# A change to a kernel

A Trainium2 kernel in raw Bass. Each change is traced through the code before it is run; then its result is given, and at the end why.

## The inputs

From the reference program:

~~~python
kernel_name = 'mk_gnn_resnorm_d1_gnn_r8_b42399'
_drawn_inputs = setup_inputs
def setup_inputs(seed: int=0):
    np.random.seed(seed)
    _w = jnp.asarray
    def _rec_inputs():
        import jax
        import jax.numpy as jnp
        _gk = jax.random.key(seed)
        x = -0.000202 + 1 * jax.random.normal(jax.random.fold_in(_gk, 1), (12500, 128), jnp.float32)
        _s = jax.random.randint(jax.random.fold_in(_gk, 2), (200000,), 0, 12500, jnp.int32)
        _d = jax.random.randint(jax.random.fold_in(_gk, 3), (200000,), 0, 12500, jnp.int32)
        _loop = jnp.arange(12500, dtype=jnp.int32)
        src = jnp.concatenate([_s, _d, _loop])
        dst = jnp.concatenate([_d, _s, _loop])
        _o = jnp.argsort(dst, stable=True)
        src = src[_o]
        dst = dst[_o]
        return (x, src, dst)
    x, src, dst = _rec_inputs()
    def _L0_gnn_setup():
        import jax, jax.numpy as jnp
        import numpy as np
        N_NODES = 6250
        N_EDGES = 100000
        IN_FEAT = 128
        OUT_FEAT = 128
        key = jax.random.key(seed)
        ks = jax.random.split(key, 9)
        s = 1.0 / np.sqrt(IN_FEAT)
        return {'x': jax.random.normal(ks[0], (N_NODES, IN_FEAT), dtype=jnp.float32), 'src': jax.random.randint(ks[1], (N_EDGES,), 0, N_NODES), 'dst': jax.random.randint(ks[2], (N_EDGES,), 0, N_NODES), 'W1': jax.random.uniform(ks[3], (IN_FEAT, OUT_FEAT), jnp.float32, -s, s), 'b1': jax.random.uniform(ks[4], (OUT_FEAT,), jnp.float32, -s, s), 'W2': jax.random.uniform(ks[5], (OUT_FEAT, 1), jnp.float32, -s, s), 'b2': jax.random.uniform(ks[6], (1,), jnp.float32, -s, s), 'W4': jax.random.uniform(ks[7], (IN_FEAT, OUT_FEAT), jnp.float32, -s, s), 'b4': jax.random.uniform(ks[8], (OUT_FEAT,), jnp.float32, -s, s)}
    _L0_gnn_all = _L0_gnn_setup()
    _L0_gnn_in = {k: v for k, v in _L0_gnn_all.items() if k in ('W1', 'b1', 'W2', 'b2', 'W4', 'b4')}
    del _L0_gnn_all
    return {'x': x, 'src': src, 'dst': dst, 'L0_gnn_W1': _L0_gnn_in['W1'], 'L0_gnn_b1': _L0_gnn_in['b1'], 'L0_gnn_W2': _L0_gnn_in['W2'], 'L0_gnn_b2': _L0_gnn_in['b2'], 'L0_gnn_W4': _L0_gnn_in['W4'], 'L0_gnn_b4': _L0_gnn_in['b4']}
def setup_inputs(seed=0):
    import zlib
    import numpy as np
    out = dict(_drawn_inputs(seed))
    spreads = {}
    factors = {'L0_gnn_b1': 26.638}
    for name, (base, spread) in spreads.items():
        noise = np.random.default_rng([zlib.crc32(name.encode()), seed]).standard_normal(out[name].shape)
        drawn = base * np.exp(spread * noise) if base else spread * noise
        out[name] = jnp.asarray(drawn.astype(out[name].dtype))
    for name, factor in factors.items():
        out[name] = (out[name] * factor).astype(out[name].dtype)
    return out
~~~

## The kernel

This version passes the check below. Parts that the changes do not touch are left out, as marked.

~~~python
import concourse.bass as bass
from concourse import mybir
from contextlib import ExitStack
FP32 = mybir.dt.float32
BF16 = mybir.dt.bfloat16
I32 = mybir.dt.int32
ALU = mybir.AluOpType
ACT = mybir.ActivationFunctionType
AX = mybir.AxisListType
P = 128
F = 128
EPS = 1e-5
ROUND = 12582912.0
BT = 7
NB = 4
K = BT * NB
CHUNK = K * P
BATCH = BT * P
NEAR = 42
WK = 3 * NEAR
SW = F + 2
RB = 6
SB = 3
SLOTS = 4
DB = 2
HELD = 21
EVERY = 5
EARLY = 3
FULL = CHUNK + 102
PART = CHUNK - BATCH + 76
BITS = 7
FIELD = 256
NONE = FIELD - 1
HELD_ROW = 96
ROWS_AT = HELD - 5
SRC_AT = ROWS_AT - 5
PACE = {10: 12, 13: 18, 16: 24}
PAIRS = (BT + 1) // 2
# ... lines 39 to 45 stand in the diff
class Sizes:
    def __init__(self, nodes, edges):
        self.nodes, self.edges = nodes, edges
        self.starts = [0]
        while edges - self.starts[-1] >= self.length(len(self.starts) - 1):
            self.starts.append(self.starts[-1] + self.length(len(self.starts) - 1))
        self.chunks = len(self.starts) - 1
        self.batches = self.chunks * NB
        self.left = edges - self.starts[-1]
        assert 0 < self.left <= 2 * P
        self.tail_tiles = -(-self.left // P)
        self.held_chunks = [c for c in range(self.chunks) if self.is_held(c)]
        assert len(self.held_chunks) == HELD
        others = [c for c in range(self.chunks) if not self.is_held(c)]
        self.tail_row = len(others)
        assert self.tail_row < HELD_ROW
# ... lines 62 to 64 left out
        self.tiles = self.rows * K
# ... lines 66 to 69 left out
        self.tp = max(n for n in range(1, P + 1) if nodes % (n * GT) == 0)
        self.each = nodes // self.tp
        self.groups = self.each // GT
        self.held = [c * NB for c in self.held_chunks]
        assert min(b - a for a, b in zip([0] + self.held, self.held)) >= PAIRS * STEPS and self.groups > 16
# ... lines 75 to 78 left out
    def length(c):
        return BATCH + PART if Sizes.is_held(c) else FULL
class Chain:
    def __init__(self, eng, sem, before):
        self.eng, self.sem, self.count = eng, sem, before
    def __call__(self, ins):
        ins.then_inc(self.sem, 1)
        self.count = self.count + 1
        self.eng.wait_ge(self.sem, self.count)
# ... lines 88 to 90 left out
def build(nc, x, src, dst, W1, b1, W2, b2, W4, b4, x_cols, x_turned, held_src, src_rows, dst_rows_in, firsts, out):
    z = Sizes(x.shape[0], src.shape[0])
    with ExitStack() as ctx:
        def sb(name, shape, dt=FP32):
            return ctx.enter_context(nc.sbuf_tensor(name, shape, dt))
        def ps(name, shape, dt=FP32):
            return ctx.enter_context(nc.psum_tensor(name, shape, dt))
        def sem(name):
            return ctx.enter_context(nc.semaphore(name))
# ... lines 100 to 103 left out
        rel_of = nc.dram_tensor("rel_of", (z.rows, CHUNK), BF16, kind="Internal").ap()
        near_of = nc.dram_tensor("near_of", (z.rows, NB), FP32, kind="Internal").ap()
# ... lines 106 to 119 left out
        before = sb("before", [P, P])
        lists = sb("lists", [P, z.tiles + z.tiles // 2], I32)
        src_at = lists[:, 0:z.tiles]
        rel = lists[:, z.tiles:z.tiles + z.tiles // 2].bitcast(BF16)
        held_at = sb("held_at", [P, HELD * BT], I32)
        near_all = sb("near_all", [P, z.rows * NB])
        near_row = sb("near_row", [P, z.rows * NB], I32)
        neg_ids = sb("neg_ids", [P, z.rows * NB])
        base_i = sb("base_i", [P, z.chunks], I32)
        base_f = sb("base_f", [P, z.chunks])
        step = sb("step", [P, z.chunks])
        first_i = sb("first_i", [P, z.chunks], I32)
        row_base = sb("row_base", [P, 1])
        row_first = sb("row_first", [P, 1])
        row_gap = sb("row_gap", [P, 1])
        row_end = sb("row_end", [P, 1])
        row_cap = sb("row_cap", [P, 1])
        row_last = sb("row_last", [P, 1])
        is_tail = sb("is_tail", [P, 1])
        end_at = sb("end_at", [P, 3])
        near_lin = sb("near_lin", [P, NB])
        last_lin = sb("last_lin", [P, NB])
        held_ends = sb("held_ends", [P, 2])
# ... lines 143 to 148 stand in the diff
        gath = arena[:, :].rearrange("p (t f) -> p t f", f=2 * F)
        held_x = sb("held_x", [P, HELD * BT, F])
        held_u = sb("held_u", [P, BT, F])
        held_xT = sb("held_xT", [P, 2, P])
        dst_rows = sb("dst_rows", [P, 2, DB * BATCH], BF16)
        parts = sb("parts", [P, 2 * NB, F], BF16)
        away = sb("away", [P, 2, BATCH], BF16)
        hot_ne = sb("hot_ne", [P, 2, BATCH], BF16)
        edge_rows = sb("edge_rows", [P, SB * BT * (P + SW)])
        hot_en = edge_rows[:, 0:SB * BT * P].rearrange("p (s t n) -> p s t n", s=SB, t=BT)
        diff = sb("diff", [P, BT, F])
        logit = sb("logit", [P, 2, BT])
        scaled_x = edge_rows[:, SB * BT * P:].rearrange("p (s t f) -> p s t f", s=SB, t=BT)
        window = sb("window", [P, 3, F])
        winT = sb("winT", [P, 2, P])
# ... lines 164 to 168 left out
        sums = sb("sums", [P, SW])
# ... lines 170 to 176 left out
        bits = sb("bits", [P, 1], I32)
        square = sb("square", [P, 1])
        rstd = sb("rstd", [P, 1])
        yout = sb("yout", [P, 2, F])
        spare_row = sb("spare_row", [P, 1])
        flag_f = sb("flag_f", [P, 1])
        flag = sb("flag", [P, 1], I32)
        taken = [0]
        def in_arena(n):
            lo = taken[0]
            taken[0] = lo + n
            assert taken[0] <= RB * BT * 2 * F
            return arena[:, lo:lo + n]
        loops_out = in_arena(FULL).bitcast(I32)
        group_cols = in_arena(COLS * GT * z.tp).rearrange("p (s t n) -> p s t n", s=COLS, t=GT)
        group_u = in_arena(STAGES * GT * F).rearrange("p (s t f) -> p s t f", s=STAGES, t=GT)
# ... lines 193 to 203 stand in the diff
        g_src = in_arena(1).bitcast(I32)
        g_dst = in_arena(1).bitcast(I32)
        g_xs = in_arena(F)
        g_xd = in_arena(F)
        g_theta = in_arena(F)
        g_thetaT = in_arena(P)
        g_hidden = in_arena(P)
        g_wgt = in_arena(1)
        g_dst_f = in_arena(1)
        g_same = in_arena(P)
        g_earlier = in_arena(P)
        g_dup = in_arena(1)
        g_shift = in_arena(1)
        g_to_f = in_arena(1)
        g_to = in_arena(1).bitcast(I32)
        g_terms = in_arena(F + 1)
        g_rows = in_arena(F + 1)
        g_acc = in_arena(F + 1)
        g_x = in_arena(F)
# ... lines 223 to 229 stand in the diff
        ps_hid = ps("ps_hid", [P, 512])
        ps_col = ps_log[:, P:2 * P]
        turns = [ps_sum, ps_win]
        def ps_sums(c):
            return turns[c % 2][:, 0:SW]
# ... lines 235 to 242 stand in the diff
            lo = (g % 2) * BT
            return ps_log[:, lo:lo + tiles_of(g)]
        const_in = sem("const_in")
        w_in = sem("w_in")
        iota_done = sem("iota_done")
        const_chain = sem("const_chain")
        const_done = sem("const_done")
        held_src_in = sems("held_src_in", 2)
        rows_in = sem("rows_in")
        first_in = sem("first_in")
        base_chain = sem("base_chain")
        base_ready = sem("base_ready")
        rows_link = sem("rows_link")
        rows_read = sem("rows_read")
        near_lin_ready = sem("near_lin_ready")
        near_of_out = sem("near_of_out")
        near_in = sem("near_in")
# ... lines 260 to 266 stand in the diff
        lists_ready = sem("lists_ready")
        group_in = sems("group_in", COLS)
        turned = sem("turned")
        turn_copied = sem("turn_copied")
        table_out = sems("table_out", STAGES)
        window_in = sems("window_in", 3)
        win_ready = sem("win_ready")
        own_ready = sem("own_ready")
        win_read = sem("win_read")
        high_ready = sem("high_ready")
        rest_ready = sem("rest_ready")
        mid_ready = sem("mid_ready")
        low_ready = sem("low_ready")
        parts_out = sems("parts_out", 2)
        parts_in = sems("parts_in", 2 * NB)
# ... lines 282 to 335 left out
        def chunk_of(g):
            return min(g // NB, last_chunk)
        def chunk_and_place(g):
            return chunk_of(g), g - chunk_of(g) * NB
        def row_and_place(g):
            return (z.tail_row, 0) if g == z.batches else (z.row[g // NB], g % NB)
        def near_no(g):
            r, j = row_and_place(g)
            return r * NB + j
# ... lines 345 to 347 left out
        def end_of(c):
            return all_batches if c == last_chunk else (c + 1) * NB
# ... lines 350 to 353 left out
        place = {g: n for n, g in enumerate(ringed)}
        def slot_of(g):
            return (place[g] % RB) * BT
        def landed(g):
            return 16 * (BT * (place[g] // RB) + tiles_of(g))
        def held_step(g):
            for h, at in enumerate(z.held):
                n = g - (z.held[h - 1] + 1 if h else 0)
                if g < at:
# ... lines 363 to 370 left out
        R, W = z.rows, FULL
        held_rows = slice(HELD_ROW, HELD_ROW + HELD)
        def place_bases(dve):
            v = nc.vector
            link = Chain(dve, base_chain, 0)
# ... lines 376 to 380 left out
            link(v.tensor_tensor(step[:, 1:c], base_f[:, 0:c - 1], base_f[:, 1:c], ALU.subtract))
        def place_rows(dve):
            v = nc.vector
            link = Chain(dve, rows_link, 0)
            v.memset(extremes[:, :], 0.0)
            v.memset(none[:, :], NONE)
            v.tensor_scalar(is_tail[:, :], row_no[:, :], float(z.tail_row), None, ALU.is_equal)
            link(v.tensor_scalar(row_end[:, :], row_no[:, :], float(HELD_ROW), float(BATCH + PART - FULL),
                                 ALU.is_ge, ALU.mult))
            link(v.tensor_scalar(row_end[:, :], row_end[:, :], float(FULL), None, ALU.add))
            link(v.scalar_tensor_tensor(row_end[:, :], is_tail[:, :], float(z.left - FULL), row_end[:, :],
                                        ALU.mult, ALU.add))
            v.tensor_scalar(row_cap[:, :], is_tail[:, :], float(z.tail_tiles * P - CHUNK), float(CHUNK),
                            ALU.mult, ALU.add)
            link(v.tensor_scalar(row_last[:, :], is_tail[:, :], P - 1.0, None, ALU.add))
            dve.wait_ge(rows_in, 16 * 2)
# ... lines 397 to 409 stand in the diff
                                   ALU.add, ALU.subtract)
            link(v.tensor_scalar(held_field[held_rows, :], row_dst[held_rows, 0:BATCH], row_base[held_rows, :], None,
# ... lines 412 to 437 stand in the diff
            dve.wait_ge(near_lin_ready, 1)
            for n, at in enumerate((0, P, CHUNK - P)):
                v.tensor_scalar(end_at[0:R, n:n + 1], row_end[0:R, :], float(at), None, ALU.subtract)
            link(v.tensor_copy(last_lin[0:R, NB - 1:NB], extremes[0:R, 5:6]))
            for n in range(3):
                at = v.tensor_scalar(beyond[0:R, n, :], ps_col[0:R, :], end_at[0:R, n:n + 1], None, ALU.is_ge)
            link(at)
# ... lines 445 to 459 stand in the diff
                              ps_turn[n % 4][:, 0:GT * R].rearrange("p (t r) -> p t r", t=GT))\
# ... lines 461 to 471 stand in the diff
            v.tensor_scalar(near_row[:, :], near_all[:, :], 3.0, None, ALU.mult).then_inc(near_ready, 1)
            v.tensor_scalar(neg_ids[:, :], near_all[:, :], node_no[:, :], -1.0, ALU.add, ALU.mult)\
                .then_inc(near_ready, 1)
        def in_table(a, k):
            return a.rearrange("(p i) f -> p i f", i=z.each)[:, k * GT:(k + 1) * GT, :]
        def load_group(sp, k):
            s = k % COLS
            sp.dma_start(group_cols[:, s, :, :], x_turned[:, k * GT:(k + 1) * GT, :]).then_inc(group_in[s], 16)
        def copy_x(sp, k):
            each = z.nodes // z.groups
            sp.dma_start(table[k * each:(k + 1) * each, F:2 * F], x[k * each:(k + 1) * each, :]).then_inc(x_copied, 16)
        def project_group(pe, k):
            s, bank = k % COLS, ps_group[k % BANKS]
            pe.wait_ge(group_in[s], 16 * (k // COLS + 1))
            wait(pe, turn_copied, k - BANKS + 1)
            for t in range(GT):
                last = nc.tensor.matmul(bank[0:z.tp, t, :], group_cols[:, s, t, :], w14[:, 0:F],
                                        start=True, stop=True)
            last.then_inc(turned, 1)
        def copy_group(act, k):
# ... lines 492 to 495 left out
            nc.scalar.copy(group_u[0:z.tp, s, :, :], ps_group[k % BANKS][0:z.tp, :, :]).then_inc(turn_copied, 1)
            act.wait_ge(turn_copied, k + 1)
            act.dma_start(in_table(table, k)[:, :, 0:F], group_u[0:z.tp, s, :, :]).then_inc(table_out[s], 16)
        def turn_held(pe, h, q):
            pe.wait_ge(held_in, 16 * BT * HELD)
            wait(pe, held_u_copied, h * PAIRS + q)
            for t, e in enumerate(pair(q)):
                last = nc.tensor.transpose(ps_hid[:, t * P:(t + 1) * P], held_x[:, h * BT + e, :], ident[:, :])
            last.then_inc(heldT_ready, 1)
        def copy_heldT(act, h, q):
# ... lines 506 to 508 left out
            nc.scalar.copy(held_xT[:, 0:n, :], ps_hid[:, 0:n * P].rearrange("p (t e) -> p t e", e=P))\
                .then_inc(heldT_copied, 1)
        def project_held(pe, h, q):
            pe.wait_ge(heldT_copied, h * PAIRS + q + 1)
            for t, e in enumerate(pair(q)):
                last = nc.tensor.matmul(ps_hid[:, (2 + t) * P:(3 + t) * P], held_xT[:, t, :], w14[:, 0:F],
                                        start=True, stop=True)
            last.then_inc(held_u_ready, 1)
        def copy_held(act, h, q):
# ... lines 518 to 521 left out
            nc.scalar.copy(held_u[:, 2 * q:2 * q + n, :],
                           ps_hid[:, 2 * P:(2 + n) * P].rearrange("p (t f) -> p t f", f=F)).then_inc(held_u_copied, 1)
        def clamped(of, lo, hi, most):
            return nc.values_load_multi_w_load_instructions(
                of[0:1, lo:hi], engines=[mybir.EngineType.SP], min_val=0, max_val=most,
                skip_runtime_bounds_check_because="place_bases clamps it to this range")[1]
        def load_parts(sp, g, row):
            buf = g % (2 * NB)
            sp.dma_start(parts[0:WK, buf, :], parts_of[chunk_of(g) % SLOTS, bass.ds(row, WK), :])\
                .then_inc(parts_in[buf], 16)
        def store_parts(sp, c):
# ... lines 533 to 543 left out
            lo, hi = c * NB, end_of(c)
            rows = clamped(near_row, near_no(lo), near_no(lo) + NB, 3 * (P - NEAR))
            if c == last_chunk:
                rows = rows + clamped(near_row, near_no(z.batches), near_no(z.batches) + 1, 3 * (P - NEAR))
            for g in range(lo, hi):
                load_parts(sp, g, rows[g - lo])
# ... lines 550 to 560 left out
        def windows_sync(sp):
# ... lines 562 to 570 left out
            sp.dma_start(row_src[0:z.rows, :], src_rows).then_inc(rows_in, 16)
            sp.dma_start(row_dst[0:z.rows, :], dst_rows_in).then_inc(rows_in, 16)
# ... lines 573 to 591 left out
            sp.dma_start(near_of, near_lin[0:z.rows, :]).then_inc(near_of_out, 16)
            sp.wait_ge(near_of_out, 16)
            sp.sem_inc(sp_gate, 1)
            sp.dma_start(near_all[:, :], near_of.rearrange("(a r) j -> a (r j)", a=1).to_broadcast([P, z.rows * NB]))\
                .then_inc(near_in, 16)
            sp.wait_ge(rel_lin_ready, 1)
            sp.sem_inc(sp_gate, 1)
            sp.dma_start(rel_of, rel_lin[0:z.rows, :]).then_inc(rel_of_out, 16)
# ... lines 600 to 610 left out
            sp.sem_inc(sp_gate, 1)
        def windows_gpsimd(pool):
            for h, g in enumerate(z.held):
                if h in (0, EARLY):
                    pool.wait_ge(held_src_in[h // EARLY], 16)
                    pool.sem_inc(pool_gate, 1)
                if h == SRC_AT:
                    pool.wait_ge(rows_read, 1)
                    pool.sem_inc(pool_gate, 1)
                if h in PACE:
                    pool.wait_ge(turned, PACE[h])
                    pool.sem_inc(pool_gate, 1)
                for t in range(BT):
                    ids = bass.IndirectOffsetOnAxis(ap=held_at[:, h * BT + t:h * BT + t + 1], axis=0)
                    nc.gpsimd.indirect_dma_start(held_x[:, h * BT + t, :], None, x, ids).then_inc(held_in, 16)
# ... lines 626 to 632 stand in the diff
                    pool.wait_ge(scaled, ringed[n - RB] + 1)
                    pool.sem_inc(pool_gate, 1)
                if n >= 2:
                    pool.wait_ge(z_ready, ringed[n - 2] + 1)
                for t in range(tiles_of(g)):
                    at = first_tile(g) + t
                    ids = bass.IndirectOffsetOnAxis(ap=src_at[:, at:at + 1], axis=0)
                    nc.gpsimd.indirect_dma_start(gath[:, slot_of(g) + t, :], None, table, ids)\
                        .then_inc(gathered[place[g] % RB], 16)
        def windows_tensor(pe):
            def own_side(g):
                b, buf = g % 2, g % (2 * NB)
                wait(pe, relu_ready, g - 1)
                pe.wait_ge(parts_in[buf], 16 * (g // (2 * NB) + 1))
                pe.wait_ge(hot_ready, g + 1)
                for t in range(tiles_of(g)):
                    last = nc.tensor.matmul(ps_z[b][:, t, :], hot_ne[0:WK, b, t * P:(t + 1) * P],
# ... lines 650 to 655 left out
            def add_up(g):
# ... lines 657 to 662 left out
                for t in range(tiles_of(g)):
                    last = nc.tensor.matmul(ps_sums(c), hot_en[:, b, t, :], scaled_x[:, b, t, :],
# ... lines 665 to 672 left out
            def turn_lists():
                pe.wait_ge(turn_rows_ready, 1)
                for n in range(TURNS):
                    wait(pe, lists_copied, n - 3)
                    for t in range(GT):
                        at = (n * GT + t) * P
                        last = nc.tensor.transpose(ps_turn[n % 4][:, t * R:(t + 1) * R], turn_rows[0:R, at:at + P],
                                                   ident[0:R, 0:R])
# ... lines 681 to 708 left out
        def windows_scalar(act):
            def load_dst_rows(p):
                r, j = row_and_place(p * DB)
                n = sum(tiles_of(g) for g in range(p * DB, min(all_batches, (p + 1) * DB))) * P
                nc.scalar.dma_start(dst_rows[0:WK, p % 2, 0:n],
                                    rel_of[r:r + 1, j * BATCH:j * BATCH + n].to_broadcast([WK, n]))\
                    .then_inc(rows_of_dst_in[p % 2], 16)
            def distance(g):
                b, p, lo = g % 2, g // DB, g % DB * BATCH
# ... lines 718 to 720 left out
                nc.scalar.activation(away[0:WK, b, 0:n], dst_rows[0:WK, p % 2, lo:lo + n], ACT.Abs,
                                     bias=neg_ids[0:WK, near_no(g):near_no(g) + 1]).then_inc(away_ready, 1)
            def one_hot(g):
# ... lines 724 to 727 left out
                nc.scalar.activation(hot_ne[0:WK, b, 0:n], away[0:WK, b, 0:n], ACT.Relu, bias=ones_col[0:WK, :],
                                     scale=-1.0).then_inc(hot_ready, 1)
            def gate(g):
                b, n = g % 2, tiles_of(g)
                wait(act, summed, g + 1 - SB)
                act.wait_ge(logit_ready, g + 1)
                nc.scalar.activation(ps_wgt(g), logit[:, b, 0:n], ACT.Sigmoid, bias=b2_col[:, :])\
                    .then_inc(wgt_ready, 1)
                nc.scalar.activation(scaled_x[:, g % SB, 0:n, F], logit[:, b, 0:n], ACT.Sigmoid, bias=b2_col[:, :])\
                    .then_inc(wgt_col_ready, 1)
            def high(c):
                act.wait_ge(own_ready, c + 1)
                wait(act, parts_out[c % 2], 16 * (c // 2))
                nc.scalar.copy(stage[:, c % 2, 0, :], own[:, :]).then_inc(high_ready, 1)
            def mid(c):
                act.wait_ge(rest_ready, c + 1)
# ... lines 744 to 754 stand in the diff
            for g in range(3):
                distance(g)
                one_hot(g)
            load_dst_rows(2)
            for g in range(all_batches):
                c, j = chunk_and_place(g)
                if j == 1 and c < last_chunk:
                    mid(c + 1)
                gate(g)
                if g == 0:
                    high(1)
                if j == 3 and c + 2 <= last_chunk:
                    high(c + 2)
                if g + 3 < all_batches:
                    distance(g + 3)
                    one_hot(g + 3)
# ... lines 771 to 778 left out
        def inverse_root(link):
            v = nc.vector
            link(v.tensor_scalar(var[:, :], mv[:, 1:2], EPS, None, ALU.add))
            v.tensor_scalar(neg_half[:, :], var[:, :], -0.5, None, ALU.mult)
            link(v.tensor_scalar(bits[:, :], var[:, :].bitcast(I32), 1, None, ALU.logical_shift_right))
            link(v.tensor_scalar(rstd[:, :].bitcast(I32), bits[:, :], -1.0, float(0x5F3759DF), ALU.mult, ALU.add))
            for _ in range(3):
                link(v.scalar_tensor_tensor(square[:, :], rstd[:, :], rstd[:, :], neg_half[:, :],
                                            ALU.mult, ALU.mult))
                link(v.scalar_tensor_tensor(rstd[:, :], square[:, :], 1.5, rstd[:, :], ALU.add, ALU.mult))
        ROWS, NORM = 4, 9
        def windows_vector(dve):
            v = nc.vector
            def difference(g):
# ... lines 793 to 797 left out
                else:
                    dve.wait_ge(gathered[place[g] % RB], landed(g))
                    u = gath[:, slot_of(g):slot_of(g) + n, 0:F]
                v.tensor_tensor(ps_z[b][:, 0:n, :], ps_z[b][:, 0:n, :], u, ALU.subtract).then_inc(z_read, 1)
                dve.wait_ge(z_read, g + 1)
            def weigh(g):
                b, n = g % 2, tiles_of(g)
                wait(dve, logit_ready, g)
                v.scalar_tensor_tensor(diff[:, 0:n, :], ps_z[b][:, 0:n, :], 0.0,
                                       w2_rows[:, :].rearrange("p (a f) -> p a f", a=1).to_broadcast([P, n, F]),
                                       ALU.max, ALU.mult).then_inc(relu_ready, 1)
            def add_logit(g):
# ... lines 810 to 812 left out
                v.tensor_reduce(logit[:, b, 0:n], diff[:, 0:n, :], AX.X, ALU.add).then_inc(logit_ready, 1)
            def one_hot_rows(g):
                b, n, lo = g % SB, tiles_of(g), first_tile(g)
                wait(dve, summed, g + 1 - SB)
                v.tensor_tensor(hot_en[:, b, 0:n, :],
                                ps_col.rearrange("p (a n) -> p a n", a=1).to_broadcast([P, n, P]),
                                rel[:, lo:lo + n].rearrange("p (t a) -> p t a", a=1).to_broadcast([P, n, P]),
                                ALU.is_equal).then_inc(hot_en_ready, 1)
            def scale_rows(g):
# ... lines 822 to 825 left out
                v.tensor_tensor(scaled_x[:, g % SB, 0:n, 0:F], rows,
                                ps_wgt(g).rearrange("p (t a) -> p t a", a=1).to_broadcast([P, n, F]), ALU.mult)\
# ... lines 828 to 831 left out
            def take_window(c):
                dve.wait_ge(win_ready, c + 1)
                wait(dve, low_ready, c)
                v.tensor_tensor(own[:, :], ps_window(c)[:, 0:F], b1_rows[:, :], ALU.add).then_inc(own_ready, 1)
                wait(dve, rows_done, c - 2)
                v.tensor_tensor(lin[:, c % 3, :], ps_window(c)[:, F:2 * F], b4_rows[:, :], ALU.add).then_inc(win_read, 1)
            def take_high(c):
                dve.wait_ge(high_ready, c + 1)
                v.tensor_tensor(rest[:, :], own[:, :], stage[:, c % 2, 0, :], ALU.subtract).then_inc(rest_ready, 1)
            def low(c):
                dve.wait_ge(mid_ready, c + 1)
                v.tensor_tensor(stage[:, c % 2, 2, :], rest[:, :], stage[:, c % 2, 1, :], ALU.subtract)\
                    .then_inc(low_ready, 1)
            def select_carry(c):
                v.tensor_scalar(carry_sel[:, c % 2, :], col_minus_row[:, :], step[:, c:c + 1], None,
                                ALU.is_equal).then_inc(carry_ready, 1)
            def finish_rows(c):
                link = Chain(dve, rows_chain, c * ROWS)
                dve.wait_ge(sums_out, c + 1)
                dve.wait_ge(win_read, c + 1)
                link(v.tensor_scalar(plus_one[:, :], sums[:, F:SW], 1.0, None, ALU.add))
                link(v.scalar_tensor_tensor(mix[:, :], window[:, c % 3, :], plus_one[:, 0:1],
                                            sums[:, 0:F], ALU.mult, ALU.subtract))
                v.scalar_tensor_tensor(y[:, :], lin[:, c % 3, :], plus_one[:, 1:2],
                                       mix[:, :], ALU.mult, ALU.add).then_inc(rows_done, 1)
# ... lines 857 to 860 left out
            def normalise(c):
                link = Chain(dve, norm_chain, c * NORM)
# ... lines 863 to 865 left out
                v.scalar_tensor_tensor(yout[:, c % 2, :], y[:, :], mv[:, 0:1], rstd[:, :].to_broadcast([P, F]),
                                       ALU.subtract, ALU.mult).then_inc(y_ready, 1)
            def judge():
                n = z.rows
                link = Chain(dve, judge_chain, 0)
                v.tensor_reduce(extremes[:, 6:7], step[:, 1:z.chunks], AX.X, ALU.max)
                v.tensor_reduce(extremes[:, 7:8], step[:, 1:z.chunks], AX.X, ALU.min)
                v.scalar_tensor_tensor(row_cap[0:n, :], is_tail[0:n, :], float(CHUNK), row_end[0:n, :],
                                       ALU.mult, ALU.add)
                v.tensor_tensor(extremes[0:n, 5:6], extremes[0:n, 5:6], row_last[0:n, :], ALU.subtract)
                link(v.scalar_tensor_tensor(last_lin[0:n, :], last_lin[0:n, :], P - 1.0, near_lin[0:n, :],
                                            ALU.min, ALU.subtract))
                v.tensor_reduce(extremes[0:n, 8:9], last_lin[0:n, :], AX.X, ALU.max)
                v.tensor_reduce(extremes[0:n, 9:10], last_lin[0:n, :], AX.X, ALU.min)
                link(v.tensor_scalar(extremes[0:n, 4:5], row_cap[0:n, :], CHUNK - P + 1.0, None, ALU.subtract))
                for w, (e, most) in enumerate(((0, 0.0), (1, 1.0), (3, 0.0), (5, 0.0), (6, 0.0), (8, NEAR - 1.0))):
                    v.tensor_scalar(wrong[:, w:w + 1], extremes[:, e:e + 1], most, None, ALU.is_gt)
                for w, (e, least) in enumerate(((2, 0.0), (4, 0.0), (7, -float(P)), (9, 0.0))):
                    v.tensor_scalar(wrong[:, 6 + w:7 + w], extremes[:, e:e + 1], least, None, ALU.is_lt)
                v.tensor_scalar(wrong[:, 10:11], base_f[:, 0:1], 0.0, None, ALU.not_equal)
                link(v.tensor_scalar(wrong[:, 11:12], base_f[:, last_chunk:z.chunks], float(z.last_base), None,
                                     ALU.not_equal))
                v.tensor_reduce(bad[:, :], wrong[:, :], AX.X, ALU.add).then_inc(judged, 1)
# ... lines 889 to 900 stand in the diff
                c, j = chunk_and_place(g)
                difference(g)
                weigh(g)
                if j == 1 and c < last_chunk:
                    low(c + 1)
                one_hot_rows(g)
                add_logit(g)
                if g == 0:
                    take_window(1)
                if j == 3 and c + 2 <= last_chunk:
                    take_window(c + 2)
                if j == 1 and c:
                    take_sums(c - 1)
                scale_rows(g)
                if j == 0 and c < last_chunk:
# ... lines 916 to 930 left out
        def constants_vector(dve):
            v = nc.vector
            dve.wait_ge(iota_done, 2)
            link = Chain(dve, const_chain, 0)
            v.tensor_scalar(ident[:, :], col_minus_row[:, :], 0.0, None, ALU.is_equal)
            v.tensor_scalar(before[:, :], col_minus_row[:, :], 0.0, None, ALU.is_lt)
            v.tensor_scalar(ps_col, col_minus_row[:, :], row_no[:, :], None, ALU.add)
            link(v.tensor_scalar(part_no[:, :], row_no[:, :], 1.0, 1.0 / 3.0, ALU.subtract, ALU.mult))
            link(v.tensor_scalar(node_no[:, :], part_no[:, :], ROUND, None, ALU.add))
            link(v.tensor_scalar(node_no[:, :], node_no[:, :], ROUND, None, ALU.subtract))
            v.memset(ones_col[:, :], 1.0)
            v.memset(hot_ne[:, :, :], 0.0)
            v.tensor_scalar(spare_row[:, :], row_no[:, :], float(z.nodes), None, ALU.add).then_inc(const_done, 1)
# ... lines 944 to 948 left out
        def check_vector(dve):
            link = Chain(dve, flag_chain, 0)
# ... lines 951 to 953 left out
        G, tiles = z.gp, z.edge_turns * GU
# ... lines 955 to 962 left out
        def general_sync(sp):
            sp.wait_ge(g_clear, 1)
            per = z.nodes // G
            assert per % ZR == 0
# ... lines 967 to 987 left out
            sp.wait_ge(g_tile, tiles + 1)
            node_tiles(sp, node)
        def general_gpsimd(pool):
            def edge(t, i, u):
# ... lines 992 to 999 left out
                nc.gpsimd.indirect_dma_start(acc, bass.IndirectOffsetOnAxis(ap=g_to[0:G, :], axis=0),
                                             g_rows[0:G, :], None, compute_op=ALU.add)\
# ... lines 1002 to 1005 left out
        def general_tensor(pe):
            def edge(t, i, u):
# ... lines 1008 to 1014 left out
                nc.tensor.matmul(ps_hid[:, 0:G], w14[:, 0:F], g_thetaT[:, 0:G], start=True, stop=True)\
# ... lines 1016 to 1021 left out
                nc.tensor.matmul(ps_sum[0:G, 0:F + 1], g_same[0:G, 0:G], g_terms[0:G, :],
# ... lines 1023 to 1031 left out
        def general_scalar(act):
            def edge(t, i, u):
                act.wait_ge(g_thetaT_ready, t + 1)
                nc.scalar.copy(g_thetaT[:, 0:G], ps_rel[1][:, 0:G]).then_inc(g_thetaT_copied, 1)
                act.wait_ge(g_hid_ready, t + 1)
                nc.scalar.activation(g_hidden[:, 0:G], ps_hid[:, 0:G], ACT.Relu, bias=b1_col[:, :])\
                    .then_inc(g_relu_ready, 1)
                act.wait_ge(g_logit_ready, t + 1)
                nc.scalar.activation(g_wgt[0:G, :], ps_log[0:G, 0:1], ACT.Sigmoid, bias=b2_col[0:G, :])\
                    .then_inc(g_wgt_ready, 1)
            def node(n, i, u):
                act.wait_ge(g_xT_ready, n + 1)
                nc.scalar.copy(g_xT[:, 0:G], ps_rel[1][:, 0:G]).then_inc(g_xT_copied, 1)
            edge_tiles(act, edge)
            node_tiles(act, node)
        def general_vector(dve):
# ... lines 1048 to 1052 left out
            def edge(t, i, u):
                link = Chain(dve, g_chain, t * EDGE)
                dve.wait_ge(g_x_in[u], 32 * (i + 1))
                v.tensor_tensor(g_theta[0:G, :], g_xd[0:G, :], g_xs[0:G, :], ALU.subtract)\
# ... lines 1057 to 1060 left out
                v.tensor_scalar(g_same[0:G, 0:G], ps_rel[0][0:G, 0:G], g_dst_f[0:G, :], None, ALU.is_equal)\
                    .then_inc(g_same_ready, 1)
                dve.wait_ge(g_same_ready, t + 1)
                link(v.tensor_tensor(g_earlier[0:G, 0:G], g_same[0:G, 0:G], before[0:G, 0:G], ALU.mult))
                link(v.tensor_reduce(g_dup[0:G, :], g_earlier[0:G, 0:G], AX.X, ALU.max))
                link(v.tensor_tensor(g_shift[0:G, :], spare_row[0:G, :], g_dst_f[0:G, :], ALU.subtract))
                link(v.scalar_tensor_tensor(g_to_f[0:G, :], g_shift[0:G, :], g_dup[0:G, :], g_dst_f[0:G, :],
                                            ALU.mult, ALU.add))
# ... lines 1069 to 1071 left out
                v.tensor_scalar(g_terms[0:G, 0:F], g_theta[0:G, :], g_wgt[0:G, :], None, ALU.mult)\
# ... lines 1073 to 1075 left out
                v.tensor_copy(g_rows[0:G, :], ps_sum[0:G, 0:F + 1]).then_inc(g_rows_ready, 1)
            def node(n, i, u):
                link = Chain(dve, gn_chain, n * NODE)
                dve.wait_ge(g_node_in[u], 32 * (i + 1))
                link(v.tensor_tensor(g_mix[0:G, :], g_x[0:G, :], g_acc[0:G, 0:F], ALU.add))
                dve.wait_ge(g_lin_ready, n + 1)
                link(v.tensor_tensor(g_lin[0:G, :], ps_win[0:G, 0:F], b4_rows[0:G, :], ALU.add))
                link(v.scalar_tensor_tensor(y[0:G, :], g_lin[0:G, :], g_acc[0:G, F:F + 1], g_mix[0:G, :],
                                            ALU.mult, ALU.add))
# ... lines 1085 to 1088 left out
                v.tensor_scalar(yout[0:G, 0, :], y[0:G, :], mv[0:G, 0:1], rstd[0:G, :],
                                ALU.subtract, ALU.mult).then_inc(g_y_ready, 1)
# ... lines 1091 to 1123 left out
def lay_out(inputs):
# ... lines 1125 to 1128 left out
    src_rows = _np.zeros((z.rows, FULL), src.dtype)
    dst_rows = _np.zeros((z.rows, FULL + 1), dst.dtype)
    after = _np.append(dst, dst.dtype.type(z.nodes))
    at = {r: (z.starts[c], z.length(c)) for c, r in z.row.items()}
    at[z.tail_row] = (z.starts[-1], z.left)
    for r in range(z.rows):
        lo, n = at.get(r, at[0])
        src_rows[r, :n] = src[lo:lo + n]
        dst_rows[r, :n + 1] = after[lo:lo + n + 1]
        dst_rows[r, n + 1:] = after[lo + n]
    held = _np.stack([src[z.starts[c]:z.starts[c] + BATCH] for c in z.held_chunks])
# ... lines 1140 to 1158 left out
~~~

## The check

Each version is built for the chip and then run in the instruction-level simulator with its race detector on. The run must end, and the outputs must be finite and agree with the reference within bounds. A version can fail by a data race, a semaphore race, a deadlock, NaN or inf, wrong values, a read of memory that it has not written, or a refusal by the build. The simulator fills memory that was never written with NaN and refuses most reads of bytes that still belong to an earlier tile.

## Change 1, to the kernel above

~~~diff
--- before.py
+++ after.py
@@ -39,7 +39,9 @@
 STEPS = 4
 GT = 4
 COLS = 8
-BANKS = 6
+BANKS = 2
+PIECES = 4
+HALVES = 2
 STAGES = 4
 GU = 4
 ZR = 10
@@ -143,6 +145,7 @@
         none = sb("none", [P, P], I32)
         beyond = sb("beyond", [P, 3, P], I32)
         extremes = sb("extremes", [P, 10])
+        loop_gaps = sb("loop_gaps", [P, PIECES])
         wrong = sb("wrong", [P, 12])
         bad = sb("bad", [P, 1])
         arena = sb("arena", [P, RB * BT * 2 * F])
@@ -193,11 +196,11 @@
         slots_of_x = held_x[:, :, :].rearrange("p t f -> p (t f)")
         row_dst = slots_of_x[:, ROWS_AT * BT * F:ROWS_AT * BT * F + FULL + 1].bitcast(I32)
         row_src = slots_of_x[:, SRC_AT * BT * F:SRC_AT * BT * F + FULL].bitcast(I32)
-        keep = edge_rows[:, 0:FULL]
+        ends = edge_rows[:, 0:FULL]
         turn_rows = edge_rows[:, 0:CHUNK]
         work = lists[:, 0:FULL]
-        work_f = work.bitcast(FP32)
         held_field = diff[:, :, :].rearrange("p t f -> p (t f)").bitcast(I32)
+        fields = turn_rows[:, 0:z.tiles].bitcast(I32)
         rel_lin = loops_out.bitcast(BF16)[:, 0:CHUNK]
         taken[0] = 0
         g_zero = in_arena(ZR * (F + 1))
@@ -223,7 +226,8 @@
         g_xT = in_arena(P)
         g_lin = in_arena(F)
         g_mix = in_arena(F)
-        ps_z = [ps(f"ps_z{n}", [P, 2 * GT, F]) for n in range(2)]
+        ps_both = ps("ps_both", [P, 4 * GT, F])
+        ps_z = [ps_both[:, 2 * GT * n:2 * GT * (n + 1), :] for n in range(2)]
         ps_sum = ps("ps_sum", [P, 512])
         ps_win = ps("ps_win", [P, 512])
         ps_log = ps("ps_log", [P, 512])
@@ -235,8 +239,12 @@
         def ps_window(c):
             bank = ps_win if c == 1 else turns[(c + 1) % 2]
             return bank[:, 2 * F:4 * F]
-        ps_group = [ps_z[0][:, 0:GT, :], ps_z[0][:, GT:2 * GT, :], ps_z[1][:, 0:GT, :], ps_z[1][:, GT:2 * GT, :]] + [
-            bank[:, :].rearrange("p (t f) -> p t f", f=F) for bank in (ps_hid, ps_sum)]
+        ps_group = [bank[:, :].rearrange("p (t f) -> p t f", f=F) for bank in (ps_hid, ps_sum)]
+        ps_rows = ps_both[:, :, :].rearrange("p t f -> p (t f)")
+        ps_place = ps_rows[:, 0:2 * GT * F]
+        ps_differ = ps_rows[:, 2 * GT * F:4 * GT * F]
+        ps_bit = ps_rows.bitcast(I32)
+        assert -(-FULL // PIECES) <= 2 * GT * F and FULL // HALVES <= 4 * GT * F and FULL % HALVES == 0
         ps_turn = [ps_z[n // 2][:, n % 2 * GT:n % 2 * GT + GT, :].rearrange("p t f -> p (t f)") for n in range(4)]
         ps_rel = [ps_z[n][:, 0:GT, :].rearrange("p t f -> p (t f)") for n in range(2)]
         def ps_wgt(g):
@@ -260,7 +268,10 @@
         near_ready = sem("near_ready")
         rel_lin_ready = sem("rel_lin_ready")
         rel_of_out = sem("rel_of_out")
+        rows_closed = sem("rows_closed")
+        act_chain = sem("act_chain")
         turn_rows_ready = sem("turn_rows_ready")
+        src_ready = sem("src_ready")
         lists_turned = sem("lists_turned")
         lists_copied = sem("lists_copied")
         lists_chain = sem("lists_chain")
@@ -397,13 +408,23 @@
             v.tensor_scalar(row_base[0:R, :], row_dst[0:R, 0:1], z.last_base, None, ALU.min)
             v.tensor_copy(row_first[0:HELD_ROW, :], row_dst[0:HELD_ROW, 0:1])
             v.tensor_copy(row_first[held_rows, :], row_dst[held_rows, BATCH:BATCH + 1])
-            v.tensor_tensor(work_f[0:R, :], row_src[0:R, :], row_dst[0:R, 0:W], ALU.not_equal)
-            link(v.tensor_tensor(keep[0:R, :], row_dst[0:R, 1:W + 1], row_dst[0:R, 0:W], ALU.is_equal))
-            link(v.scalar_tensor_tensor(work_f[0:R, :], keep[0:R, :], 0.0, work_f[0:R, :], ALU.is_equal, ALU.mult))
-            link(v.tensor_reduce(extremes[0:R, 0:1], work_f[0:R, :], AX.X, ALU.max))
-            link(v.tensor_tensor(work_f[0:R, :], row_dst[0:R, 1:W + 1], row_dst[0:R, 0:W], ALU.subtract))
-            v.tensor_reduce(extremes[0:R, 1:2], work_f[0:R, :], AX.X, ALU.max)
-            link(v.tensor_reduce(extremes[0:R, 2:3], work_f[0:R, :], AX.X, ALU.min))
+            link(v.memset(loop_gaps[:, :], 0.0))
+            for n in range(PIECES):
+                lo, hi = n * W // PIECES, (n + 1) * W // PIECES
+                place, differ = ps_place[0:R, 0:hi - lo], ps_differ[0:R, 0:hi - lo]
+                link(v.tensor_scalar(place, row_dst[0:R, lo:hi], row_first[0:R, :], None, ALU.subtract))
+                v.scalar_tensor_tensor(ends[0:R, lo:hi], row_dst[0:R, lo + 1:hi + 1], row_first[0:R, :], place,
+                                       ALU.subtract, ALU.subtract)
+                link(v.scalar_tensor_tensor(differ, row_src[0:R, lo:hi], row_first[0:R, :], place,
+                                            ALU.subtract, ALU.not_equal))
+                v.scalar_tensor_tensor(place, ends[0:R, lo:hi], 0.0, place, ALU.is_equal, ALU.mult)
+                link(v.tensor_tensor(differ, ends[0:R, lo:hi], differ, ALU.mult))
+                v.scalar_tensor_tensor(loops_out[0:R, lo:hi], row_src[0:R, lo:hi], float(FIELD), place,
+                                       ALU.mult, ALU.add)
+                link(v.tensor_reduce(loop_gaps[0:R, n:n + 1], differ, AX.X, ALU.max))
+            v.tensor_reduce(extremes[0:R, 0:1], loop_gaps[0:R, :], AX.X, ALU.max)
+            v.tensor_reduce(extremes[0:R, 1:2], ends[0:R, :], AX.X, ALU.max)
+            v.tensor_reduce(extremes[0:R, 2:3], ends[0:R, :], AX.X, ALU.min)
             v.tensor_tensor(row_gap[0:R, :], row_first[0:R, :], row_base[0:R, :], ALU.subtract)
             v.tensor_tensor(extremes[0:R, 5:6], row_dst[0:R, W:W + 1], row_base[0:R, :], ALU.subtract)
             v.scalar_tensor_tensor(row_end[0:R, :], row_end[0:R, :], row_first[0:R, :], row_dst[0:R, W:W + 1],
@@ -412,26 +433,25 @@
                                  ALU.subtract))
             v.tensor_scalar(held_ends[held_rows, :], row_dst[held_rows, 0:2 * (BATCH - 1):BATCH - 1],
                             row_base[held_rows, :], None, ALU.subtract)
-            v.tensor_scalar(work[held_rows, 0:BATCH], keep[held_rows, 0:BATCH], -float(NONE), float(NONE),
-                            ALU.mult, ALU.add)
+            v.tensor_scalar(work[held_rows, 0:BATCH], ends[held_rows, 0:BATCH], float(NONE), None, ALU.mult)
             link(v.tensor_tensor(extremes[0:R, 3:4], row_end[0:R, :], row_cap[0:R, :], ALU.subtract))
             link(v.tensor_tensor(held_field[held_rows, :], held_field[held_rows, :], work[held_rows, 0:BATCH], ALU.max))
-            link(v.scalar_tensor_tensor(work_f[0:R, :], row_src[0:R, :], float(FIELD), row_dst[0:R, 0:W],
-                                        ALU.mult, ALU.add))
-            link(v.scalar_tensor_tensor(loops_out[0:R, :], work_f[0:R, :], row_first[0:R, :], keep[0:R, :],
-                                        ALU.subtract, ALU.mult))
+            link(v.tensor_scalar(none[0:R, :], none[0:R, :], row_gap[0:R, :], None, ALU.subtract))
             v.memset(loops_out[held_rows, 0:BATCH], 0).then_inc(rows_read, 1)
             dve.wait_ge(rows_read, 1)
             for bit in range(BITS):
                 by = 1 << bit
-                link(v.tensor_scalar(work[0:R, by:W], loops_out[0:R, by:W], by, None, ALU.bitwise_and))
-                link(v.copy_predicated(loops_out[0:R, 0:W - by], work[0:R, by:W], loops_out[0:R, by:W]))
-            link(v.tensor_scalar(loops_out[0:R, 0:CHUNK], loops_out[0:R, 0:CHUNK], row_gap[0:R, :], None, ALU.add))
-            link(v.tensor_copy(loops_out[held_rows, 0:BATCH], held_field[held_rows, :]))
+                for n in range(HALVES):
+                    lo, hi = n * W // HALVES, min((n + 1) * W // HALVES, W - by)
+                    link(v.tensor_scalar(ps_bit[0:R, 0:hi - lo], loops_out[0:R, lo + by:hi + by], by, None,
+                                         ALU.bitwise_and))
+                    link(v.copy_predicated(loops_out[0:R, lo:hi], ps_bit[0:R, 0:hi - lo],
+                                           loops_out[0:R, lo + by:hi + by]))
             link(v.tensor_scalar(work[0:R, 0:CHUNK], loops_out[0:R, 0:CHUNK], NONE, None, ALU.bitwise_and))
             firsts_of = work[0:R, 0:CHUNK].rearrange("p (j e) -> p j e", e=BATCH)
-            v.tensor_copy(last_lin[0:R, 0:NB - 1], firsts_of[:, 0:NB - 1, BATCH - 1])
-            link(v.tensor_scalar(near_lin[0:R, :], firsts_of[:, :, 0], 0.0, float(P - NEAR), ALU.max, ALU.min))
+            v.tensor_scalar(last_lin[0:R, 0:NB - 1], firsts_of[:, 0:NB - 1, BATCH - 1], row_gap[0:R, :], None, ALU.add)
+            link(v.tensor_scalar(near_lin[0:R, :], firsts_of[:, :, 0], row_gap[0:R, :], 0.0, ALU.add, ALU.max))
+            link(v.tensor_scalar(near_lin[0:R, :], near_lin[0:R, :], float(P - NEAR), None, ALU.min))
             v.tensor_copy(last_lin[held_rows, 0:1], held_ends[held_rows, 1:2])
             v.tensor_scalar(near_lin[held_rows, 0:1], held_ends[held_rows, 0:1], 0.0, float(P - NEAR), ALU.max, ALU.min)\
                 .then_inc(near_lin_ready, 1)
@@ -445,15 +465,13 @@
             for n, lo in enumerate((0, P, CHUNK - P)):
                 v.copy_predicated(loops_out[0:R, lo:lo + P], beyond[0:R, n, :], none[0:R, :])
                 at = v.copy_predicated(work[0:R, lo:lo + P], beyond[0:R, n, :], none[0:R, :])
-            link(at)
-            v.tensor_copy(turn_rows[0:R, :], loops_out[0:R, 0:CHUNK]).then_inc(turn_rows_ready, 1)
-            dve.wait_ge(turn_rows_ready, 1)
-            v.tensor_copy(rel_lin[0:R, :], work[0:R, 0:CHUNK]).then_inc(rel_lin_ready, 1)
-            dve.wait_ge(rel_lin_ready, 1)
+            at.then_inc(rows_closed, 1)
+            dve.wait_ge(rows_closed, 1)
         TURNS = K // GT
         def take_lists(dve):
             v = nc.vector
             to = src_at.rearrange("p (r t) -> p t r", t=K)
+            dve.wait_ge(rel_lin_ready, 1)
             for n in range(TURNS):
                 dve.wait_ge(lists_turned, n + 1)
                 v.tensor_copy(to[:, n * GT:(n + 1) * GT, :],
@@ -461,11 +479,8 @@
                     .then_inc(lists_copied, 1)
             dve.wait_ge(lists_copied, TURNS)
             link = Chain(dve, lists_chain, 0)
-            fields = turn_rows[:, 0:z.tiles].bitcast(I32)
             link(v.tensor_scalar(fields, src_at, NONE, None, ALU.bitwise_and))
-            link(v.tensor_scalar(src_at, src_at, 8, None, ALU.logical_shift_right))
-            v.tensor_copy(rel, fields).then_inc(lists_ready, 1)
-            dve.wait_ge(lists_ready, 1)
+            v.tensor_scalar(src_at, src_at, 8, None, ALU.logical_shift_right).then_inc(src_ready, 1)
         def place_near(dve):
             v = nc.vector
             dve.wait_ge(near_in, 16)
@@ -626,7 +641,7 @@
             wait_for_table(pool)
             pool.wait_ge(judged, 1)
             pool.wait_ge(rel_of_out, 16)
-            pool.wait_ge(lists_ready, 1)
+            pool.wait_ge(src_ready, 1)
             pool.sem_inc(pool_gate, 1)
             for n, g in enumerate(ringed):
                 if n >= RB:
@@ -744,11 +759,23 @@
                 nc.scalar.copy(stage[:, c % 2, 1, :], rest[:, :]).then_inc(mid_ready, 1)
             for k in range(z.groups):
                 copy_group(act, k)
+            def close_rows():
+                link = Chain(act, act_chain, 0)
+                act.wait_ge(rows_closed, 1)
+                link(nc.scalar.activation(turn_rows[0:R, :], loops_out[0:R, 0:CHUNK], ACT.Relu, bias=row_gap[0:R, :]))
+                nc.scalar.copy(turn_rows[held_rows, 0:BATCH], held_field[held_rows, :]).then_inc(turn_rows_ready, 1)
+                link(nc.scalar.activation(rel_lin[0:R, :], work[0:R, 0:CHUNK], ACT.Relu, bias=row_gap[0:R, :]))
+                nc.scalar.copy(rel_lin[held_rows, 0:BATCH], held_field[held_rows, :]).then_inc(rel_lin_ready, 1)
+            def copy_rel():
+                act.wait_ge(lists_chain, 1)
+                nc.scalar.copy(rel, fields).then_inc(lists_ready, 1)
+            close_rows()
             high(0)
             act.wait_ge(rel_of_out, 16)
             act.sem_inc(act_gate, 1)
             for p in range(2):
                 load_dst_rows(p)
+            copy_rel()
             mid(0)
             act.wait_ge(const_in, 16 * 6)
             act.wait_ge(near_ready, 2)
@@ -889,12 +916,13 @@
             place_bases(dve)
             place_rows(dve)
             judge()
-            take_lists(dve)
-            v.memset(scaled_x[:, :, :, F + 1:SW], 1.0)
-            place_near(dve)
             dve.wait_ge(const_in, 16 * 6)
             take_window(0)
+            take_lists(dve)
             take_high(0)
+            place_near(dve)
+            dve.wait_ge(lists_ready, 1)
+            v.memset(scaled_x[:, :, :, F + 1:SW], 1.0)
             low(0)
             check_vector(dve)
             for g in range(all_batches):
~~~

### Trace

1. Hunks in order.
- BANKS goes 6 to 2. PIECES=4 and HALVES=2 are new. `loop_gaps` [P,4] is new.
- `keep` becomes `ends`, `work_f` goes, and `fields` moves up to the views.
- `ps_z` becomes two halves of `ps_both` (4 banks). `ps_group` becomes ps_hid and ps_sum. `ps_place`, `ps_differ` and `ps_bit` view `ps_both`.
- Semaphores `rows_closed`, `act_chain` and `src_ready` are new.
- `place_rows` works in pieces through PSUM. `row_gap` is added later, and `none` holds NONE minus the gap.
- The last copies of `place_rows` move to ScalarE (`close_rows`). The `rel` copy moves to `copy_rel`.
- Pool waits on `src_ready`. The vector order becomes take_window(0), take_lists, take_high(0), place_near, wait lists_ready, memset, low(0).

2. PSUM space. Before: two 2-bank `ps_z` plus ps_sum, ps_win, ps_log and ps_hid, 8 banks. After: 16*128*4 = 8192 bytes, 4 banks, plus the same four, 8. The halves of `ps_both` start at bank multiples, so each ps_z[b][:, t, :] stays inside a bank. In SBUF the one new tensor, `loop_gaps`, holds 16 bytes a partition.

3. Groups. nodes=12500: tp=125, each=100, groups=25. k=0 uses ps_hid, k=1 ps_sum; k=2 waits turn_copied >= 1, so group 0 has been copied out. k=24 waits >= 23, and 23 copies include group 22, the last user of ps_hid. The rotation is sound. Can PE reuse ps_hid for held transposes before group 24 is copied? `turn_held` itself has no such wait. `turn_lists` waits turn_rows_ready, which ScalarE now raises after all of `copy_group`; everything PE issues after it is ordered. Where the first `turn_held` is issued stands in left-out lines.

4. Pieces. W=3584+102=3686; bounds are 0, 921, 1843, 2764, 3686, so widths are 921 or 922, at most 1024. row_first is written by two unlinked copies; `link(v.memset(loop_gaps...))` follows and waits, so both are complete. `place` is linked; `ends` is unlinked, but the linked `differ` comes later on the strict FIFO queue, so its wait covers it. The rewrite of `place` is covered by the next link, before `loops_out` reads it. The linked reduce ends the trip before the next overwrites both areas. Each instruction has one PSUM tensor input and an SBUF one, and the outputs are 4-byte: the Trainium skill's PSUM page allows one PSUM input per VectorE instruction and requires 4-byte writes.

5. Arithmetic. ends = next minus current destination, zero off an end. The old predicate multiplied (keep==0) by src != dst; the new one is ends times that flag, the same sign test for sorted input. Old values at ends were 0; now they are src*256 + 0. Could that move a loop edge in the compaction? Bits 0..6 of src*256 are zero, so the mask is zero there as before. The largest value, about 12499*256+255, is below 2^24 and exact in fp32. Held rows have negative places in the first 896 columns; `v.memset(loops_out[held_rows, 0:BATCH], 0)` clears them.

6. Halves. by=1, n=0: mask from columns 1..1843 into 1843 PSUM words, copy into 0..1842. n=1: lo=1843, hi=3685, mask from 1844..3685. The first half reads column 1843 before the second rewrites it, and the second reads nothing below 1844. by=64: first half reads up to 1906, second writes 1843..3621 afterwards. This equals the single pass. Mask and copy are both linked; int32 PSUM is written before it is read.

7. row_gap moved late. `none` becomes 255-gap; it is computed after a link that follows row_gap's writer. Relu(x+gap) gives 255 at masked places, and src*256+field+gap elsewhere, nonnegative. near_lin adds the gap, clamps below by 0, then above by 86; one old instruction did both clamps. For held rows column 0 of near_lin and last_lin is overwritten from held_ends. The old copy of held_field into loops_out is replaced by two ScalarE copies over rows 96..116, so the fields agree. bf16 holds integers through 255 exactly.

8. `close_rows`. It waits rows_closed, raised by the last predicated copy on `work`; the FIFO puts the loops_out copies earlier. The first activation reads loops_out and is linked (act_chain 1). The held copy overwrites turn_rows after that. `rel_lin` aliases loops_out, and its write comes after the linked read. act_chain 2 precedes the held rel_lin copy. SP stores rel_lin after rel_lin_ready.

9. Buffers shared after that. take_lists writes src_at, aliasing `work`: closed by `dve.wait_ge(rel_lin_ready, 1)`. `fields` overwrites turn_rows after lists_copied reaches 7, so PE has read it. `fields` spans words 0..3275 of edge_rows, and scaled_x starts at word 2688: does the memset hit it while ScalarE reads? `dve.wait_ge(lists_ready, 1)` stands before the memset, and also before one_hot_rows reads `rel`. diff, aliasing held_field, is rewritten only in weigh(0), after rel_lin_ready. Pool reads src_at after src_ready, on the shift itself; its gather into the arena also waits rel_of_out, after ScalarE's last loops_out read.

10. row_src and row_dst lie in held_x slots 11 and up. All their reads precede the memset that raises rows_read, and Pool waits rows_read at h=11. The removed late row_src read has moved earlier.

11. DVE on ps_both against PE. PE's groups no longer touch those banks. The next shown PE writes there are `turn_lists`, behind rows_closed, then ScalarE, then turn_rows_ready. No same-bank overlap with another engine remains in the printed lines.

12. Deadlock. DVE now needs win_ready before it takes the lists. If PE issued turn_lists before window 0, PE would stop on lists_copied at n=4 while DVE waits win_ready. PE's issue order is in left-out lines and is not known. Window 0 uses ps_win, outside the list banks. No printed line closes a cycle. ScalarE: close_rows needs only DVE's rows_closed; high(0) needs take_window(0); rel_of_out needs SP; copy_rel needs lists_chain 1, which take_lists raises before DVE waits high_ready or lists_ready; mid(0) needs take_high. That chain ends. place_near comes before DVE's lists_ready wait, so SP's later need of near_ready is met.

13. Semaphore counts: lists_chain now reaches 1 and ScalarE waits 1; src_ready, rows_closed and lists_ready rise once each. ScalarE converts int32 inputs to fp32 or bf16 there; the Trainium skill gives it FP32 internal compute and no bar on this is printed.

14. Weighing: no fault is certain. The main remaining risks are the unseen PE order against take_window(0) and the placement of the first held transpose after group 24. The riskiest new access is ScalarE reading `fields` beneath scaled_x, closed by `dve.wait_ge(lists_ready, 1)`. The forecast is that the version passes.

Verdict before the run: it passes the check (chance of passing: 75 in 100).

### Result

The version passed the check. It also gave the right result on a Trainium2 chip.

## Why change 1 passed

A near version failed with a data race:

~~~text
RaceCondition: Single-core race (core 0)
WRITE(lists) without proper synchronization with prior op READ(lists) which is Activation instruction #53, but this WRITE is only synchronized with Activation instructions through #52.
Prior Instruction I-29152 : ACT Activation out=[dt.bfloat16@arena_set:[[21504, 117], [1, 3584]]] in=[dt.int32@lists_set:[[4914, 117], [1, 3584]], dt.float32@row_gap_set:[[1, 117], [1, 1]], 1, 0] func=ActivationFunctionType.Relu  update:S[act_chain]++1
Current Instruction I-35215 : DVE TensorCopy wait:S[lists_turned]>=1 out=[dt.int32@lists_set:[[4914, 128], [1, 4], [28, 117]]] in=[dt.float32@ps_both_set:[[2048, 128], [1, 468]]]  update:S[lists_copied]++1
~~~

From that version to this one:

~~~diff
--- before.py
+++ after.py
@@ -472,4 +472,5 @@
             v = nc.vector
             to = src_at.rearrange("p (r t) -> p t r", t=K)
+            dve.wait_ge(rel_lin_ready, 1)
             for n in range(TURNS):
                 dve.wait_ge(lists_turned, n + 1)
@@ -775,6 +776,6 @@
             for p in range(2):
                 load_dst_rows(p)
+            copy_rel()
             mid(0)
-            copy_rel()
             act.wait_ge(const_in, 16 * 6)
             act.wait_ge(near_ready, 2)
@@ -916,11 +917,11 @@
             place_rows(dve)
             judge()
+            dve.wait_ge(const_in, 16 * 6)
+            take_window(0)
             take_lists(dve)
+            take_high(0)
+            place_near(dve)
             dve.wait_ge(lists_ready, 1)
             v.memset(scaled_x[:, :, :, F + 1:SW], 1.0)
-            place_near(dve)
-            dve.wait_ge(const_in, 16 * 6)
-            take_window(0)
-            take_high(0)
             low(0)
             check_vector(dve)
~~~

The place that could most easily have broken is the reuse of `lists`. `work` is `lists[:, 0:FULL]` and `src_at` is `lists[:, 0:z.tiles]`, so `take_lists` writes bytes that `close_rows` now reads on ScalarE with `ACT.Relu` into `rel_lin`. Before the change the vector engine made that copy itself and waited.

The near version's message names the pair: activation #53 reads `lists` (3584 words on 117 rows) and writes bf16 into `arena`; the vector copy waits only for `lists_turned` >= 1 and overwrites `lists`. It was ordered with ScalarE "only" through #52. That is likely the held copy which raises `turn_rows_ready`: tensor-engine transposes start from that, and `lists_turned` follows. #53 is issued after it, so nothing covered its read.

The passing version adds `dve.wait_ge(rel_lin_ready, 1)` before the loop. `rel_lin_ready` is raised by the copy after the linked #53, and `link` makes ScalarE wait on `act_chain` first, so the wait covers the read.

The deciding rule, that a write to bytes another engine still reads needs a wait covering that read, comes from the message; a skill page agrees that engines run in parallel and meet only through semaphores.

The trace in hindsight. Step 9 decided it: "closed by `dve.wait_ge(rel_lin_ready, 1)`" is exactly the line the near version lacked.

Step 4 is false in "Each instruction has one PSUM tensor input and an SBUF one": the first `tensor_scalar` has one tensor input, `row_dst` in SBUF, and the `tensor_reduce` reads only `differ` in PSUM. No instruction there takes two PSUM tensors, so the conclusion stands.

Step 14 named the `fields` read as riskiest, while the near run failed on `work`.

Steps 3 and 12 rested on left-out lines for the tensor engine's order. The pass settles that no deadlock and no race on `ps_hid` arose from it, and the right result on the chip also answers step 13's doubt about int32 inputs on ScalarE.

To carry over. When a copy moves from one engine to another, check every view that aliases its source as well as its destination: a next writer of those bytes on another engine must be ordered after the moved read, for example by a wait on an increment attached to the moved read itself or to a later compute instruction or drain of its engine, or on a signal that follows such a wait or drain; a wait on one raised earlier by the same engine does not do.
